# A change to a kernel

A Trainium2 kernel in Tile for eight cores. Each change is traced through the code before it is run; then its result is given, and at the end why.

## The reference

~~~python
import numpy as np
import jax
import jax.numpy as jnp
def _softmax(x, axis=-1):
    return jax.nn.softmax(x, axis=axis)
def _gelu(x):
    return jax.nn.gelu(x, approximate=True)
def _silu(x):
    return jax.nn.silu(x)
def _sigmoid(x):
    return jax.nn.sigmoid(x)
def _layernorm(x, axis=-1, eps=1e-05):
    m = jnp.mean(x, axis=axis, keepdims=True)
    v = jnp.var(x, axis=axis, keepdims=True)
    return (x - m) / jnp.sqrt(v + eps)
def _scatter_add(tgt, idx, src, axis=0):
    return tgt.at[idx].add(src)
def _segment_sum(src, seg, n):
    return jax.ops.segment_sum(src, seg, n)
kernel_name = 'mk_adaln_d1_jaxref_r8_cdbb3a'
def setup_float32(seed: int=0):
    np.random.seed(seed)
    _w = jnp.asarray
    def _L0_attn_setup():
        import jax, jax.numpy as jnp
        import numpy as np
        B, S, HID, QK, H = (2, 256, 256, 256, 16)
        DK, DV = (QK // H, HID // H)
        EPS = 1e-05
        key = jax.random.key(0)
        ks = jax.random.split(key, 8)
        sd = 1.0 / np.sqrt(HID)
        inp = {'x': jax.random.normal(ks[0], (B, S, HID), jnp.float32), 'wq': jax.random.normal(ks[1], (HID, QK), jnp.float32) * sd, 'bq': jnp.zeros((QK,), jnp.float32), 'wk': jax.random.normal(ks[2], (HID, QK), jnp.float32) * sd, 'bk': jnp.zeros((QK,), jnp.float32), 'wv': jax.random.normal(ks[3], (HID, HID), jnp.float32) * sd, 'bv': jnp.zeros((HID,), jnp.float32), 'wg': jax.random.normal(ks[4], (HID, HID), jnp.float32) * sd, 'bg': jnp.zeros((HID,), jnp.float32), 'wo': jax.random.normal(ks[5], (HID, HID), jnp.float32) * sd, 'bo': jnp.zeros((HID,), jnp.float32), 'gn_w': jnp.ones((HID,), jnp.float32), 'gn_b': jnp.zeros((HID,), jnp.float32), 'gamma': 1.0 - jnp.exp(jnp.linspace(-np.log(32.0), -np.log(512.0), H)).astype(jnp.float32)}
        return inp
    _L0_attn_in = _L0_attn_setup()
    def _L0_ffn_setup():
        import jax, jax.numpy as jnp
        import numpy as np
        NUM_EXPERTS = 8
        TOP_K = 2
        EMB = 256
        MLP = 512
        B, S = (4, 128)
        key = jax.random.key(0)
        ks = jax.random.split(key, 5)
        scale_x = 1.0
        return {'x': jax.random.normal(ks[0], (B, S, EMB), dtype=jnp.float32), 'gate_kernel': jax.random.normal(ks[1], (EMB, NUM_EXPERTS), dtype=jnp.float32) / np.sqrt(EMB), 'w0_kernel': jax.random.normal(ks[2], (NUM_EXPERTS, EMB, MLP), dtype=jnp.float32) / np.sqrt(EMB), 'w1_kernel': jax.random.normal(ks[3], (NUM_EXPERTS, EMB, MLP), dtype=jnp.float32) / np.sqrt(EMB), 'wo_kernel': jax.random.normal(ks[4], (NUM_EXPERTS, MLP, EMB), dtype=jnp.float32) / np.sqrt(MLP)}
    _L0_ffn_in = _L0_ffn_setup()
    _L0_c = _w((lambda *s: np.random.randn(*s).astype(np.float32) * 0.05)(4, 256))
    _L0_wmod = _w((lambda *s: np.random.randn(*s).astype(np.float32) * 0.05)(256, 6 * 256) * 256 ** (-0.5))
    _d = {'L0_attn_x': _L0_attn_in['x'], 'L0_attn_wq': _L0_attn_in['wq'], 'L0_attn_bq': _L0_attn_in['bq'], 'L0_attn_wk': _L0_attn_in['wk'], 'L0_attn_bk': _L0_attn_in['bk'], 'L0_attn_wv': _L0_attn_in['wv'], 'L0_attn_bv': _L0_attn_in['bv'], 'L0_attn_wg': _L0_attn_in['wg'], 'L0_attn_bg': _L0_attn_in['bg'], 'L0_attn_wo': _L0_attn_in['wo'], 'L0_attn_bo': _L0_attn_in['bo'], 'L0_attn_gn_w': _L0_attn_in['gn_w'], 'L0_attn_gn_b': _L0_attn_in['gn_b'], 'L0_attn_gamma': _L0_attn_in['gamma'], 'L0_ffn_gate_kernel': _L0_ffn_in['gate_kernel'], 'L0_ffn_w0_kernel': _L0_ffn_in['w0_kernel'], 'L0_ffn_w1_kernel': _L0_ffn_in['w1_kernel'], 'L0_ffn_wo_kernel': _L0_ffn_in['wo_kernel'], 'L0_c': _L0_c, 'L0_wmod': _L0_wmod}
    _x0 = _d['L0_attn_x']
    _d['L0_attn_x'] = jax.random.normal(jax.random.fold_in(jax.random.key(0), 1), (4, 512, 256), dtype=_x0.dtype)
    del _x0
    return _d
def reference_float32(L0_attn_x, L0_attn_wq, L0_attn_bq, L0_attn_wk, L0_attn_bk, L0_attn_wv, L0_attn_bv, L0_attn_wg, L0_attn_bg, L0_attn_wo, L0_attn_bo, L0_attn_gn_w, L0_attn_gn_b, L0_attn_gamma, L0_ffn_gate_kernel, L0_ffn_w0_kernel, L0_ffn_w1_kernel, L0_ffn_wo_kernel, L0_c, L0_wmod):
    def _L0_attn_ref(x, wq, bq, wk, bk, wv, bv, wg, bg, wo, bo, gn_w, gn_b, gamma):
        import jax, jax.numpy as jnp
        import numpy as np
        B, S, HID, QK, H = (2, 256, 256, 256, 16)
        DK, DV = (QK // H, HID // H)
        EPS = 1e-05
        b, s, hid = x.shape
        h = gamma.shape[0]
        dk = wq.shape[1] // h
        dv = hid // h
        q = (x @ wq + bq).reshape(b, s, h, dk).transpose(0, 2, 1, 3)
        k = (x @ wk + bk).reshape(b, s, h, dk).transpose(0, 2, 1, 3)
        v = (x @ wv + bv).reshape(b, s, h, dv).transpose(0, 2, 1, 3)
        idx = jnp.arange(s)
        diff = idx[:, None] - idx[None, :]
        expn = jnp.maximum(diff, 0).astype(x.dtype)
        dmask = jnp.where(diff >= 0, gamma[:, None, None] ** expn, 0.0)
        scores = jnp.einsum('bhnd,bhmd->bhnm', q, k) * dmask
        ret = jnp.einsum('bhnm,bhmv->bhnv', scores, v)
        mean = ret.mean(axis=(2, 3), keepdims=True)
        var = ((ret - mean) ** 2).mean(axis=(2, 3), keepdims=True)
        norm = (ret - mean) * jax.lax.rsqrt(var + EPS)
        norm = norm * gn_w.reshape(h, dv)[None, :, None, :] + gn_b.reshape(h, dv)[None, :, None, :]
        ro = norm.transpose(0, 2, 1, 3).reshape(b, s, hid)
        gate = jax.nn.silu(x @ wg + bg)
        out = gate * ro @ wo + bo
        return out
    def _L0_ffn_ref(x, gate_kernel, w0_kernel, w1_kernel, wo_kernel):
        import jax, jax.numpy as jnp
        import numpy as np
        NUM_EXPERTS = 8
        TOP_K = 2
        EMB = 256
        MLP = 512
        B, S = (4, 128)
        gate_logits = jnp.einsum('bsd,de->bse', x, gate_kernel)
        top_k_weights, top_k_indices = jax.lax.top_k(gate_logits, TOP_K)
        top_k_weights = jax.nn.softmax(top_k_weights.astype(jnp.float32), axis=-1).astype(x.dtype)
        one_hot = jax.nn.one_hot(top_k_indices, NUM_EXPERTS, dtype=x.dtype)
        combine = jnp.einsum('bsk,bske->bse', top_k_weights, one_hot)
        h0 = jnp.einsum('bsd,edm->bsem', x, w0_kernel)
        h1 = jnp.einsum('bsd,edm->bsem', x, w1_kernel)
        inter = jax.nn.silu(h0) * h1
        out = jnp.einsum('bse,bsem,emd->bsd', combine, inter, wo_kernel)
        return out
    x = L0_attn_x
    mod = (_silu(L0_c) @ L0_wmod).reshape(L0_c.shape[0], 6, 1, -1)
    sa, ca, ga, sb, cb, gb = (mod[:, 0], mod[:, 1], mod[:, 2], mod[:, 3], mod[:, 4], mod[:, 5])
    ga = (2 * (ga >= 0) - 1) * jnp.maximum(jnp.abs(ga), 0.25)
    gb = (2 * (gb >= 0) - 1) * jnp.maximum(jnp.abs(gb), 0.25)
    h = _layernorm(x, axis=-1) * (1 + ca) + sa
    x = x + ga * _L0_attn_ref(h, L0_attn_wq, L0_attn_bq, L0_attn_wk, L0_attn_bk, L0_attn_wv, L0_attn_bv, L0_attn_wg, L0_attn_bg, L0_attn_wo, L0_attn_bo, L0_attn_gn_w, L0_attn_gn_b, L0_attn_gamma)
    h = _layernorm(x, axis=-1) * (1 + cb) + sb
    x = x + gb * _L0_ffn_ref(h, L0_ffn_gate_kernel, L0_ffn_w0_kernel, L0_ffn_w1_kernel, L0_ffn_wo_kernel)
    return x
_drawn_inputs = setup_float32
def setup_float32(seed=0):
    import zlib
    import numpy as np
    out = dict(_drawn_inputs(seed))
    spreads = {'L0_attn_bq': (0.0, 0.45),
     'L0_attn_bk': (0.0, 0.39),
     'L0_attn_bv': (0.0, 0.381),
     'L0_attn_bg': (0.0, 0.438),
     'L0_attn_bo': (0.0, 0.286),
     'L0_attn_gn_w': (1.0, 0.2),
     'L0_attn_gn_b': (0.0, 0.416)}
    factors = {}
    for name, (base, spread) in spreads.items():
        noise = np.random.default_rng([zlib.crc32(name.encode()), seed]).standard_normal(out[name].shape)
        drawn = base * np.exp(spread * noise) if base else spread * noise
        out[name] = jnp.asarray(drawn.astype(out[name].dtype))
    for name, factor in factors.items():
        out[name] = (out[name] * factor).astype(out[name].dtype)
    return out
def setup_inputs():
    return {k: jnp.asarray(v).astype(jnp.bfloat16) for k, v in setup_float32(0).items()}
def reference(**inputs):
    out = reference_float32(**{k: v.astype(jnp.float32) for k, v in inputs.items()})
    return jax.tree.map(lambda v: v.astype(jnp.bfloat16), out)
~~~

## The kernel

This version passes the check below. Parts that the changes do not touch are left out, as marked.

~~~python
import concourse.bass as bass
import concourse.tile as tile
from concourse import mybir
from concourse.libnrt import (
    PhysicalAddress,
    get_dma_mask_from_physical,
    logical_to_physical_core_id,
)
F32 = mybir.dt.float32
BF = mybir.dt.bfloat16
I32 = mybir.dt.int32
U32 = mybir.dt.uint32
ALU = mybir.AluOpType
ACT = mybir.ActivationFunctionType
ENG = mybir.EngineType
EPS = 1e-5
C = 96
def input_shard_spec():
    b = ("core_a", "core_b")
    spec = {"L0_attn_x": (b, None, None), "L0_c": (b, None)}
    for n in ("wq", "wk", "wv", "wg"):
        spec["L0_attn_" + n] = (None, "hbm")
    for n in ("bq", "bk", "bv", "bg", "gn_w", "gn_b", "gamma"):
        spec["L0_attn_" + n] = ("hbm",)
    return spec
def kernel(tc, ins, outs):
    nc = tc.nc
    A = {k.replace("L0_", "").replace("attn_", "").replace("ffn_", "f_"): v[:] for k, v in ins.items()}
# ... lines 29 to 31 left out
    with (
        tc.sbuf_pool(name="cst", bufs=1) as cst,
        tc.sbuf_pool(name="wts", bufs=1) as wts,
        tc.sbuf_pool(name="act", bufs=1) as act,
        tc.sbuf_pool(name="rot", bufs=2) as rot,
    ):
        def wview(n):
            return A[n].rearrange("(k p) n -> p k n", p=128)
        g8 = cst.tile([8, 1], BF, name="g8")
        nc.gpsimd.dma_start(g8[:], A["gamma"].rearrange("(h o) -> h o", o=1), allow_slow_non_contiguous=True)
        GGr = act.tile([128, 2, 256], BF, name="GGr")
        abr = act.tile([128, 2], F32, name="abr")
        F = act.tile([128, 8, 512], BF, name="F")
        Fz = F[:].rearrange("p r n -> p (r n)").bitcast(U32)
        nc.vector.memset(Fz[:, 0:1024], 0)
        nc.gpsimd.memset(Fz[:, 1024:2048], 0)
        with tc.collective(replica_groups=[list(range(8))], shared_outs=[GGr[:], abr[:], F[:]], sems=6) as cc:
            with (
# ... lines 50 to 52 left out
            ):
                ps2cm = tc.psum_pool(name="ps2", bufs=1)
                ps2 = ps2cm.__enter__()
                cT = cst.tile([128, 2], BF, name="cT")
                nc.scalar.dma_start(cT[:], A["c"].rearrange("o (k p) -> p (o k)", p=128), allow_slow_non_contiguous=True)
                wmod = wts.tile([128, 2, 1536], BF, name="wmod")
                wmv = A["wmod"].rearrange("(k p) n -> p k n", p=128)
                nc.scalar.dma_start(wmod[:, :, 0:512], wmv[:, :, 0:512])
                xb = act.tile([128, 4, 256], BF, name="xb")
                xv = A["x"][0].rearrange("(t p) d -> p t d", p=128)
                for h in range(2):
                    nc.sync.dma_start(xb[:, 2 * h:2 * h + 2, :], xv[:, 2 * h:2 * h + 2, :])
                wqT = wts.tile([128, 2, 128], BF, name="wqT")
                wkv = wts.tile([128, 2, 256], BF, name="wkv")
                wgT = wts.tile([128, 2, 128], BF, name="wgT")
                nc.sync.dma_start(wkv[:, :, 0:128], wview("wk"))
                tz = cst.tile([8, 256], BF, name="tz")
                z8 = cst.tile([8, 128], F32, name="z8")
                td = nc.dram_tensor("tdecay", [8, 256], BF)
                D = cst.tile([128, 8, 128], BF, name="D")
                nc.vector.memset(tz[:], 0.0)
                nc.vector.memset(tz[:, 127:128], 1.0)
                nc.vector.memset(z8[:], 0.0)
                zr = cst.tile([128, 128], F32, name="zr")
                brow = cst.tile([128, 256], BF, name="brow")
                ones = cst.tile([128, 128], BF, name="ones")
                cols = cst.tile([128, 6], BF, name="cols")
                colf = cst.tile([128, 6], F32, name="colf")
                gsrc = A["gamma"]
                def colload(eng, i, n):
                    eng.dma_start(cols[:, i:i + 1], A[n].rearrange("(p o) -> p o", o=1), allow_slow_non_contiguous=True)
                ident = cst.tile([128, 128], BF, name="ident")
                flip = cst.tile([128, 128], BF, name="flip")
                mhalf = cst.tile([128, 2], F32, name="mhalf")
                epsr = cst.tile([128, 1], F32, name="epsr")
                bob = cst.tile([128, 256], BF, name="bob")
                nc.vector.memset(ones[:], 1.0)
                nc.vector.memset(flip[:], 1.0)
                nc.vector.memset(ident[:], 1.0)
                nc.vector.memset(mhalf[:], -0.5)
                nc.vector.memset(epsr[:], 0.0)
                nc.vector.memset(brow[:].bitcast(U32), 0)
                nc.vector.memset(bob[:].bitcast(U32), 0)
                nc.gpsimd.affine_select(out=flip[:], in_=flip[:], pattern=[[1, 128]], compare_op=ALU.is_equal,
                                        fill=0.0, base=-127, channel_multiplier=1)
                st = act.tile([128, 4, 6], F32, name="st")
                mv = act.tile([128, 4, 2], F32, name="mv")
                rs = act.tile([128, 4], F32, name="rs")
                xn = act.tile([128, 4, 256], BF, name="xn")
                def lnstat(t):
                    nc.vector.bn_stats(st[:, t, :], xb[:, t, :])
                    nc.vector.bn_aggr(mv[:, t, :], st[:, t, :])
                def lnrstd(h):
                    ts = slice(2 * h, 2 * h + 2)
                    nc.vector.tensor_scalar(rs[:, ts], mv[:, ts, 1], EPS, None, ALU.add)
                    nc.gpsimd.tensor_tensor(rs[:, ts], rs[:, ts], mhalf[:], ALU.pow)
                lnstat(0)
                lnstat(1)
                lnrstd(0)
                nc.gpsimd.affine_select(out=ident[:], in_=ident[:], pattern=[[1, 128]], compare_op=ALU.is_equal,
                                        fill=0.0, base=0, channel_multiplier=-1)
                nc.vector.tensor_tensor_scan(tz[:, 128:256], g8[:, 0:1].to_broadcast([8, 128]), z8[:], 1.0, ALU.mult, ALU.add)
                colload(nc.sync, 0, "bq")
                colload(nc.sync, 1, "bk")
                nc.sync.dma_start(cols[:, 2:3], bass.AP(gsrc.tensor, gsrc.offset, [[1, 8], [0, 16], [1, 1]]),
                                  allow_slow_non_contiguous=True)
                nc.sync.dma_start(td[:], tz[:])
                nc.sync.dma_start(wqT[:], wview("wq"))
                nc.sync.dma_start(wkv[:, :, 128:256], wview("wv"))
                nc.sync.dma_start(brow[0:1, 0:128], A["bk"].rearrange("(o n) -> o n", o=1))
                nc.sync.dma_start(brow[0:1, 128:256], A["bv"].rearrange("(o n) -> o n", o=1))
                tda = td[:]
                for g in range(2):
                    nc.sync.dma_start(D[:, 4 * g:4 * g + 4, :], bass.AP(tda.tensor, tda.offset + g * 1024, [[1, 128], [256, 4], [1, 128]]))
                nc.sync.dma_start(wgT[:], wview("wg"))
                nc.sync.dma_start(wmod[:, :, 512:1536], wmv[:, :, 512:1536])
                wo = wts.tile([128, 2, 256], BF, name="wo")
                nc.sync.dma_start(wo[:, 0, :], A["wo"][bass.ds(hh * 128, 128), :])
                nc.sync.dma_start(wo[:, 1, :], A["wo"][bass.ds(128 - hh * 128, 128), :])
                xo = act.tile([128, 2, 256], BF, name="xo")
                nc.sync.dma_start(xo[:], A["x"][0, bass.ds(hh * 256, 256), :].rearrange("(t p) d -> p t d", p=128))
                w0 = wts.tile([128, 8, 2, 512], BF, name="w0")
                w1 = wts.tile([128, 8, 2, 512], BF, name="w1")
                w2 = wts.tile([128, 8, 4, 256], BF, name="w2")
                gk = wts.tile([128, 2, 8], BF, name="gk")
                nc.sync.dma_start(bob[0:1, :], A["bo"].rearrange("(o n) -> o n", o=1))
                nc.sync.dma_start(gk[:], A["f_gate_kernel"].rearrange("(k p) n -> p k n", p=128))
                def wload(e):
                    nc.sync.dma_start(w0[:, e], A["f_w0_kernel"][e].rearrange("(k p) n -> p k n", p=128))
                    nc.sync.dma_start(w1[:, e], A["f_w1_kernel"][e].rearrange("(k p) n -> p k n", p=128))
                    nc.sync.dma_start(w2[:, e], A["f_wo_kernel"][e].rearrange("(k p) n -> p k n", p=128))
                for e in range(2):
                    wload(e)
                ipar = cst.tile([128, 2], I32, name="ipar")
                nc.gpsimd.iota(ipar[:], pattern=[[0, 2]], base=0, channel_multiplier=1)
                vb = act.tile([128, 4, 8 * 128 + 128], BF, name="vb")
                GG = act.tile([128, 2, 2, 256], BF, name="GG")
                ob = act.tile([128, 512], BF, name="ob")
                x1 = act.tile([128, 2, 256], F32, name="x1")
                sc = cst.tile([128, 2], BF, name="sc")
                nc.scalar.activation(sc[:], cT[:], ACT.Silu)
                for h in (1, 0):
                    nc.scalar.activation(vb[:, 2 * h:2 * h + 2, :].rearrange("p c n -> p (c n)").bitcast(F32), epsr[:, 0:1].to_broadcast([128, 1152]), ACT.Copy)
                nc.gpsimd.memset(zr[:], 0.0)
                lnstat(2)
                mpar = cst.tile([128, 2], F32, name="mpar")
                bd = cst.tile([128, 128], BF, name="bd")
                bda = cst.tile([128, 128], F32, name="bda")
                tri = cst.tile([128, 128], BF, name="tri")
                itc = cst.tile([128, C], BF, name="itc")
                it8 = cst.tile([128, 8], U32, name="it8")
                scb = cst.tile([128, 2, 128], BF, name="scb")
                modc = cst.tile([128, 8], F32, name="modc")
                def sel(t, v):
                    nc.gpsimd.memset(t[:], v)
                    tv = t[:].rearrange("p (a b) -> p a b", b=16)
                    nc.gpsimd.affine_select(out=tv, in_=tv, pattern=[[-16, 8], [0, 16]], compare_op=ALU.is_ge,
                                            fill=0.0, base=0, channel_multiplier=1)
                    nc.gpsimd.affine_select(out=tv, in_=tv, pattern=[[16, 8], [0, 16]], compare_op=ALU.is_ge,
                                            fill=0.0, base=15, channel_multiplier=-1)
                def vdiag(c):
                    return vb[:, c, 0:8 * 144].rearrange("p (h x) -> p h x", x=144)[:, :, 0:16]
                dk8 = D[:, :, 127]
                Dq = cst.tile([128, 128], F32, name="Dq")
                g128 = Dq[:, 127:128]
                bqe = cst.tile([128, 2], F32, name="bqe")
                hT = act.tile([128, 2, 512], BF, name="hT")
                qeo = act.tile([128, 2, 512], BF, name="qeo")
                qd = act.tile([128, 512], BF, name="qd")
                kT = act.tile([128, 512], BF, name="kT")
                kd = act.tile([128, 3, 128], BF, name="kd")
                sb_ = act.tile([128, 3, 128], BF, name="sb_")
                st2 = act.tile([128, 4, 6], F32, name="st2")
                gab = act.tile([128, 512], F32, name="gab")
                gsg = act.tile([128, 512], F32, name="gsg")
                wos = wts.tile([128, 2, 256], BF, name="wos")
                bog = act.tile([128, 256], BF, name="bog")
                pr = ps1.tile([128, 512], F32, name="pr")
                am = [rot.tile([128, 8, 128], BF, name="am%d" % c, tag="am") for c in range(4)]
                s3 = [rot.tile([128, 512], BF, name="s3%d" % c, tag="s3") for c in range(4)]
                hs_ = [slice(0, 256), slice(256, 512)]
                def warm(n):
                    for i in range(n):
                        nc.tensor.matmul(pr[:, 0:256].rearrange("p (a n) -> p a n", a=2), ones[:],
                                         ones[:].unsqueeze(1).to_broadcast([128, 2, 128]), start=True, stop=True)
                def modcols(j0, offs):
                    pm = pp.tile([128, 4], F32, name="pm%d" % j0, tag="pp")
                    for j, off in enumerate(offs):
                        for k in range(2):
                            nc.tensor.matmul(pm[:, j:j + 1], wmod[:, k, off:off + 128], sc[:, k:k + 1],
                                             start=(k == 0), stop=(k == 1))
                    return pm
                def modcols_evac(j0, pm):
                    nc.vector.tensor_copy(modc[:, j0:j0 + 2], pm[:, 0:2])
                    nc.vector.tensor_scalar_add(modc[:, j0 + 2:j0 + 4], pm[:, 2:4], 1.0)
                def norm(h):
                    for u in (2 * h, 2 * h + 1):
                        nc.vector.tensor_scalar(xn[:, u, :], xb[:, u, :], mv[:, u, 0:1], rs[:, u:u + 1], ALU.subtract, ALU.mult)
                def transp(h):
                    pt = [pp.tile([128, 256], F32, name="pt%d%d" % (h, k), tag="pp") for k in range(2)]
                    for k in range(2):
                        for t in range(2):
                            nc.tensor.matmul(pt[k][:, t * 128:(t + 1) * 128], xn[:, 2 * h + t, k * 128:(k + 1) * 128], flip[:], start=True, stop=True)
                    nc.scalar.activation(hT[:, 0, hs_[h]], pt[0][:], ACT.Identity, bias=modc[:, 0:1], scale=modc[:, 2:3])
                    nc.vector.tensor_scalar(hT[:, 1, hs_[h]], pt[1][:], modc[:, 3:4], modc[:, 1:2], ALU.mult, ALU.add)
                def rev(a):
                    return bass.AP(a.tensor, a.offset + 127, [list(a.ap[0]), [128, 2], [-1, 128]])
                def projk(h):
                    pk = pp.tile([128, 256], F32, name="pk%d" % h, tag="pp")
                    for k in range(2):
                        nc.tensor.matmul(pk[:], wkv[:, k, 0:128], hT[:, k, hs_[h]], start=(k == 0), stop=(k == 1))
                    nc.vector.tensor_scalar(kT[:, hs_[h]], pk[:], colf[:, 1:2], None, ALU.add)
                def projq(h):
                    pq = pp.tile([128, 256], F32, name="pq%d" % h, tag="pp")
                    for k in range(2):
                        nc.tensor.matmul(pq[:].rearrange("p (c n) -> p c n", c=2), wqT[:, k, :], rev(hT[:, k, hs_[h]]), start=(k == 0), stop=(k == 1))
                    for par in range(2):
                        nc.scalar.activation(qeo[:, par, hs_[h]], pq[:], ACT.Identity, bias=bqe[:, par:par + 1], scale=mpar[:, par:par + 1])
                    return pq
                def qdec(h, pq):
                    n0 = 1 - h
                    nc.vector.scalar_tensor_tensor(qd[:, h * 256 + n0 * 128:h * 256 + 256].rearrange("p (c n) -> p c n", n=128),
                                                   pq[:, n0 * 128:256].rearrange("p (c n) -> p c n", n=128),
                                                   colf[:, 0:1], Dq[:].unsqueeze(1).to_broadcast([128, 2 - n0, 128]), ALU.add, ALU.mult)
                def projkv(c):
                    pkv = pp.tile([128, 256], F32, name="pkv%d" % c, tag="pp")
                    o = 0 if c < 3 else 128
                    for k in range(2):
                        nc.tensor.matmul(pkv[:, o:256], hT[:, k, c * 128:(c + 1) * 128], wkv[:, k, o:256], start=(k == 0), stop=False)
                    nc.tensor.matmul(pkv[:, o:256], ones[:], brow[:, o:256], start=False, stop=True)
                    nc.scalar.activation(vdiag(c), pkv[:, 128:256].rearrange("p (h x) -> p h x", x=16), ACT.Copy)
                    if c < 3:
                        nc.vector.tensor_tensor(kd[:, c, :].rearrange("p (h x) -> p h x", x=16), pkv[:, 0:128].rearrange("p (h x) -> p h x", x=16),
                                                dk8.unsqueeze(2).to_broadcast([128, 8, 16]), ALU.mult)
                def projg(h):
                    pg = pp.tile([128, 256], F32, name="pg%d" % h, tag="pp")
                    for k in range(2):
                        nc.tensor.matmul(pg[:].rearrange("p (c n) -> p c n", c=2), wgT[:, k, :], rev(hT[:, k, hs_[h]]), start=(k == 0), stop=(k == 1))
                    nc.scalar.activation(GG[:, h, 1, :], pg[:], ACT.Silu, bias=colf[:, 3:4])
                def state(c):
                    pu = pp.tile([128, 128], F32, name="pu%d" % c, tag="pp")
                    nc.tensor.matmul(pu[:], kd[:, c, :], vdiag(c), start=True, stop=True)
                    if c == 0:
                        nc.vector.tensor_tensor(sb_[:, 0, :], pu[:], bd[:], ALU.mult)
                    else:
                        um = rot.tile([128, 128], F32, name="um")
                        nc.vector.tensor_tensor(um[:], pu[:], bd[:], ALU.mult)
                        nc.vector.scalar_tensor_tensor(sb_[:, c, :], sb_[:, c - 1, :], g128, um[:], ALU.mult, ALU.add)
                def scores(c):
                    cs = slice(c * 128, (c + 1) * 128)
                    pA = ps2.tile([128, 2, 512], F32, name="psA%d" % c, tag="sA")
                    pB = ps2.tile([128, 2, 512], F32, name="psB%d" % c, tag="sB")
                    for i in range(4):
                        r = slice(32 * i, 32 * i + 32)
                        nc.tensor.matmul((pA, pB)[i // 2][:, i % 2, 0:256].rearrange("p (a n) -> p a n", a=2), kT[r, cs], qeo[r, :, cs], start=True, stop=True,
                                         tile_position=(32 * i, 0))
                    return pA, pB
                def maskA(c, pA):
                    nc.vector.tensor_tensor(am[c][:, 0:4, :].rearrange("p (i a) n -> p i (a n)", a=2), pA[:, :, 0:256],
                                            D[:, 0:4, :].rearrange("p (i a) n -> p i (a n)", a=2), ALU.mult)
                def maskB(c, pB, h0=4):
                    b = (h0 - 4) // 2
                    nc.scalar.activation(s3[c][:, b * 256:].rearrange("p (i m) -> p i m", i=2 - b), pB[:, b:2, 0:256], ACT.Copy)
                    nc.gpsimd.tensor_tensor(am[c][:, h0:8, :].rearrange("p a n -> p (a n)"), s3[c][:, b * 256:], D[:, h0:8, :].rearrange("p a n -> p (a n)"), ALU.mult)
                def retn(c):
                    cs = slice(c * 128, (c + 1) * 128)
                    if c:
                        nc.tensor.matmul(pr[:, cs], sb_[:, c - 1, :], qd[:, cs], start=True, stop=False)
                    for h in range(8):
                        nc.tensor.matmul(pr[:, cs], vb[:, c, h * 128:(h + 1) * 128], am[c][:, h, :], start=(c == 0 and h == 0), stop=(h == 7))
                    nc.vector.bn_stats(st2[:, c, :], pr[:, cs])
                def sqmean(a, b):
                    s3v = st2[:, a:b, :].rearrange("p c (h s) -> p (c h) s", s=3)
                    nc.vector.scalar_tensor_tensor(s3v[:, :, 0], s3v[:, :, 1], 64.0, s3v[:, :, 1], ALU.mult, ALU.mult)
                    if a == 0:
                        nc.vector.tensor_scalar(st2[:, 0, 0:1], st2[:, 0, 0:1], 512.0 * EPS, None, ALU.add)
                def gprod(a, b):
                    h = a // 2
                    g = slice(a % 2 * 128, a % 2 * 128 + (b - a) * 128)
                    nc.vector.tensor_tensor(GG[:, h, 0, g], pr[:, a * 128:b * 128], GG[:, h, 1, g], ALU.mult)
                def modrow(g):
                    gs = slice(g * 256, g * 256 + 256)
                    off = (512, 1280)[g]
                    pgm = pp.tile([128, 256], F32, name="pgm%d" % g, tag="pp")
                    for k in range(2):
                        nc.tensor.matmul(pgm[:], scb[:, k, :], wmod[:, k, off:off + 256], start=(k == 0), stop=(k == 1))
                    nc.scalar.activation(gab[:, gs], pgm[:], ACT.Abs, scale=2.0)
                    nc.scalar.activation(gsg[:, gs], pgm[:], ACT.Copy)
                def modrow_sign(g, part=None):
                    gs = slice(g * 256, g * 256 + 256)
                    if part != 1:
                        nc.vector.tensor_scalar(gsg[:, gs], gsg[:, gs], 0.0, 0.5, ALU.is_ge, ALU.subtract)
                    if part != 0:
                        nc.vector.scalar_tensor_tensor(gab[:, gs], gab[:, gs], 0.5, gsg[:, gs], ALU.max, ALU.mult)
                warm(12)
                norm(0)
                modcols_evac(0, modcols(0, (0, 128, 256, 384)))
                warm(4)
                lnstat(3)
                lnrstd(1)
                colload(nc.gpsimd, 3, "bg")
                colload(nc.gpsimd, 4, "gn_w")
                colload(nc.gpsimd, 5, "gn_b")
                sel(bd, 1.0)
                transp(0)
                nc.vector.tensor_scalar(ipar[:], ipar[:], 4, 1, ALU.logical_shift_right, ALU.bitwise_and)
                nc.vector.tensor_copy(mpar[:, 1:2], ipar[:, 0:1])
                nc.vector.tensor_scalar(mpar[:, 0:1], mpar[:, 1:2], -1.0, 1.0, ALU.mult, ALU.add)
                nc.vector.tensor_copy(colf[:, 0:3], cols[:, 0:3])
                nc.vector.tensor_scalar(bqe[:], mpar[:], colf[:, 0:1], None, ALU.mult)
                warm(3)
                projk(0)
                pq0 = projq(0)
                norm(1)
                transp(1)
                nc.vector.tensor_tensor_scan(Dq[:], colf[:, 2:3].to_broadcast([128, 128]), zr[:], 1.0, ALU.mult, ALU.add)
                qdec(0, pq0)
                warm(3)
# ... lines 331 to 345 left out
                retn(0)
                nc.vector.tensor_copy(scb[:], sc[:].unsqueeze(2).to_broadcast([128, 2, 128]))
                projkv(2)
                state(1)
                nc.vector.tensor_copy(colf[:, 3:6], cols[:, 3:6])
                nc.scalar.activation(bda[:], bd[:], ACT.Copy, scale=1.0 / 8192.0)
                p3 = scores(3)
                maskB(3, p3[1], 6)
# ... lines 354 to 359 left out
                projg(0)
                nc.gpsimd.iota(it8[:], pattern=[[1, 8]], base=0, channel_multiplier=0, allow_small_or_imprecise_dtypes=True)
                nc.gpsimd.iota(itc[:], pattern=[[1, C]], base=1, channel_multiplier=0, allow_small_or_imprecise_dtypes=True)
                nc.gpsimd.memset(tri[:], 1.0)
                nc.gpsimd.affine_select(out=tri[:], in_=tri[:], pattern=[[1, 128]], compare_op=ALU.is_ge,
                                        fill=0.0, base=0, channel_multiplier=-1)
                nc.gpsimd.memset(bog[:].bitcast(U32), 0)
                retn(2)
                projg(1)
                modrow(0)
                gprod(0, 2)
                ps2cm.__exit__(None, None, None)
                ps3cm = tc.psum_pool(name="ps3", bufs=1)
                ps3 = ps3cm.__enter__()
                pas = [ps3.tile([128, 256], F32, name="pa%d" % t)[:] for t in range(2)]
                pxt = [ps3.tile([128, 256], F32, name="pxt%d" % k)[:] for k in range(2)]
# ... lines 376 to 381 left out
                pst = pp.tile([128, 24], F32, name="pst", tag="pp")
# ... lines 383 to 391 left out
                ab = act.tile([128, 4], F32, name="ab")
                gm = act.tile([128, 3], F32, name="gm")
                def pair(dst, src, sem):
                    for arm in tc.SwitchCoreId([ENG.Pool]):
                        peer = arm.logical ^ 1
                        pp_ = logical_to_physical_core_id(peer, arm.node_id_4)
                        pa = PhysicalAddress.from_phys(pp_, node_id=arm.node_id_4)
                        mask = get_dma_mask_from_physical(arm.pa.phys, pp_)
                        cc.remote_dma(dst, src(peer % 2), remote_sem=sem, pid=pa.pnc, routing_id=pa.rid, dma_engine_mask=mask)
                        if sem is cc.sems[1]:
                            for sm, d in ((cc.sems[0], GGr), (sem, abr)):
                                cc.wait_inc(sm, bin(mask).count("1"), acquire=[d[:]])
                pair(GGr[:], lambda q: GG[:, q, :, :], cc.sems[0])
                nc.vector.tensor_reduce(gm[:], pst[:].rearrange("p (c s) -> p s c", s=3), mybir.AxisListType.X, ALU.add)
                nc.vector.scalar_tensor_tensor(ab[:, 3:4], gm[:, 1:2], -4096.0, gm[:, 1:2], ALU.mult, ALU.mult)
                nc.vector.scalar_tensor_tensor(ab[:, 2:3], gm[:, 0:1], gm[:, 2:3], ab[:, 3:4], ALU.add, ALU.add)
                nc.gpsimd.tensor_tensor(ab[:, 2:3], ab[:, 2:3], mhalf[:, 0:1], ALU.pow)
                gks = wts.tile([128, 2, 8], BF, name="gks")
                sbb = wts.tile([128, 2, 128], BF, name="sbb")
                rc = act.tile([128, 2, 8], F32, name="rc")
                nc.vector.tensor_scalar(ab[:, 3:4], gm[:, 1:2], -64.0, None, ALU.mult)
                modrow_sign(0, 1)
                nc.vector.tensor_tensor(gks[:], gk[:], modc[:, 6:8].unsqueeze(2).to_broadcast([128, 2, 8]), ALU.mult)
                nc.vector.tensor_tensor(ab[:, 0:1], ab[:, 2:3], colf[:, 4:5], ALU.mult)
                nc.vector.scalar_tensor_tensor(ab[:, 1:2], ab[:, 3:4], ab[:, 0:1], colf[:, 5:6], ALU.mult, ALU.add)
                pair(abr[:], lambda q: ab[:, 0:2], cc.sems[1])
                for j in range(2):
                    nc.gpsimd.tensor_tensor(wos[:, j, :], wo[:, j, :], gab[:, 0:256], ALU.mult)
                nc.vector.tensor_copy(sbb[:], modc[:, 4:6].unsqueeze(2).to_broadcast([128, 2, 128]))
                nc.vector.tensor_tensor(bog[0:1, :], bob[0:1, :], gab[0:1, 0:256], ALU.mult)
                prc = pp.tile([128, 2, 8], F32, name="prc", tag="pp")
                for k in range(2):
# ... lines 424 to 427 left out
                Gn = act.tile([128, 2, 256], BF, name="Gn")
                gb_ = act.tile([128, 2, 256], BF, name="gb")
                GGf = GG[:].rearrange("p h j n -> p (h j n)")
                def gnorm(i, raw, gate, v):
                    nc.vector.tensor_scalar(gb_[:, i, :], gate, v[:, 1:2], None, ALU.mult)
                    nc.vector.scalar_tensor_tensor(Gn[:, i, :], raw, v[:, 0:1], gb_[:, i, :], ALU.mult, ALU.add)
                gnorm(0, GGf[:, bass.ds(hh * 512, 256)], GGf[:, bass.ds(hh * 512 + 256, 256)], ab)
                for t in range(2):
                    nc.tensor.matmul(pas[t], ones[:], bog[:], start=False, stop=False)
                for k in range(2):
                    nc.tensor.matmul(pxt[k].rearrange("p (a n) -> p a n", a=2), bog[:, kbs[k]],
                                     ones[:].unsqueeze(1).to_broadcast([128, 2, 128]), start=False, stop=False)
                nc.vector.tensor_copy(rc[:], prc[:])
                nc.gpsimd.memset(w0[0:1, 2:8, 0, 0:1], 0.0)
                for e in range(2, 8):
                    wload(e)
                pl = pp.tile([128, 2, 8], F32, name="pl", tag="pp")
                st3 = act.tile([128, 2, 6], F32, name="st3")
                mv3 = act.tile([128, 2, 2], F32, name="mv3")
                rs3 = act.tile([128, 2], F32, name="rs3")
                nmr = act.tile([128, 2], F32, name="nmr")
                xn2 = act.tile([128, 2, 256], BF, name="xn2")
                x1T = act.tile([128, 2, 256], BF, name="x1T")
                lg = act.tile([128, 2, 8], F32, name="lg")
                mc = act.tile([128, 2, 8], F32, name="mc")
# ... lines 453 to 457 left out
                for t in range(2):
                    nc.tensor.matmul(pas[t], Gn[:, 1, kbs[t]], wos[:, 1, :], start=False, stop=True)
                    nc.vector.bn_stats(st3[:, t, :], pas[t])
                for k in range(2):
                    nc.tensor.matmul(pxt[k], wos[:, 1, kbs[k]], Gn[:, 1, :], start=False, stop=True)
# ... lines 463 to 465 left out
                for t in range(2):
                    nc.vector.bn_aggr(mv3[:, t, :], st3[:, t, :])
                nc.vector.tensor_scalar(rs3[:], mv3[:, :, 1], EPS, None, ALU.add)
                nc.gpsimd.tensor_tensor(rs3[:], rs3[:], mhalf[:], ALU.pow)
                nc.vector.tensor_tensor(mc[:], rc[:, 0:1, :].to_broadcast([128, 2, 8]), mv3[:, :, 0:1].to_broadcast([128, 2, 8]), ALU.mult)
                warm(2)
                modrow_sign(1, 0)
# ... lines 473 to 475 left out
                nc.vector.tensor_tensor(lg[:], pl[:], mc[:], ALU.subtract)
                nc.vector.tensor_tensor(lg[:], lg[:], rs3[:].unsqueeze(2).to_broadcast([128, 2, 8]), ALU.mult)
                nc.vector.tensor_tensor(lg[:], lg[:], rc[:, 1:2, :].to_broadcast([128, 2, 8]), ALU.add)
                nc.gpsimd.tensor_tensor(nmr[:], mv3[:, :, 0], rs3[:], ALU.mult)
                nc.gpsimd.tensor_scalar(nmr[:], nmr[:], -1.0, None, ALU.mult)
                for t in range(2):
                    nc.scalar.activation(xn2[:, t, :], pas[t], ACT.Identity, bias=nmr[:, t:t + 1], scale=rs3[:, t:t + 1])
                warm(9)
                m8 = act.tile([128, 2, 8], F32, name="m8")
                i8 = act.tile([128, 2, 8], U32, name="i8")
# ... lines 486 to 489 left out
                eq = act.tile([128, 2, 2, 8], BF, name="eq")
                nc.vector.tensor_tensor(eq[:], it8[:].unsqueeze(1).unsqueeze(1).to_broadcast([128, 2, 2, 8]),
                                        i8[:, :, 0:2].unsqueeze(3).to_broadcast([128, 2, 2, 8]), ALU.is_equal)
                psr = pp.tile([128, 2, 8], F32, name="psr", tag="pp")
# ... lines 494 to 498 left out
                sel = act.tile([128, 2, 8], BF, name="sel")
                nc.vector.tensor_tensor(sel[:], eq[:, :, 0, :], eq[:, :, 1, :], ALU.add)
                warm(6)
                cnt = act.tile([128, 1], I32, name="cnt")
                xgm = act.tile([128, 1], F32, name="xgm")
                dm = act.tile([128, 2], F32, name="dm")
                nc.vector.tensor_tensor(dm[:], m8[:, :, 0], m8[:, :, 1], ALU.subtract)
                th = act.tile([128, 2], F32, name="th")
                nc.scalar.activation(th[:], dm[:], ACT.Tanh, scale=0.5)
                slot = act.tile([128, 2, 8], BF, name="slot")
# ... lines 509 to 515 left out
            ):
                h2T = act.tile([128, 2, 256], BF, name="h2T")
                P = act.tile([128, 2, 8, C], BF, name="P")
                Pw = act.tile([128, 2, 8, C], BF, name="Pw")
                comb = act.tile([128, 2, 8], F32, name="comb")
                w12 = act.tile([128, 2, 2], F32, name="w12")
                eqw = act.tile([128, 2, 2, 8], F32, name="eqw")
                def pbuild(a, b):
                    for t in range(2):
                        nc.vector.tensor_tensor(P[:, t, a:b, :], itc[:].unsqueeze(1).to_broadcast([128, b - a, C]),
                                                slot[:, t, a:b].unsqueeze(2).to_broadcast([128, b - a, C]), ALU.is_equal)
                def weights():
                    nc.vector.tensor_scalar(w12[:, :, 0], th[:], 0.5, 0.5, ALU.mult, ALU.add)
                    nc.vector.tensor_scalar(w12[:, :, 1], th[:], -0.5, 0.5, ALU.mult, ALU.add)
                    nc.vector.tensor_tensor(eqw[:].rearrange("p t j e -> p (t j) e"), eq[:].rearrange("p t j e -> p (t j) e"),
                                            w12[:].rearrange("p t j -> p (t j)").unsqueeze(2).to_broadcast([128, 4, 8]), ALU.mult)
                    nc.vector.tensor_tensor(comb[:], eqw[:, :, 0, :], eqw[:, :, 1, :], ALU.add)
                def pwbuild(a, b):
                    for t in range(2):
                        nc.gpsimd.tensor_tensor(Pw[:, t, a:b, :], P[:, t, a:b, :],
                                                comb[:, t, a:b].unsqueeze(2).to_broadcast([128, b - a, C]), ALU.mult)
                xgT = act.tile([128, 2, 8, C], BF, name="xgT")
                PT = act.tile([C, 8, 256], BF, name="PT")
                po = [pq.tile([128, 256], F32, name="po%d" % t, tag="o") for t in range(2)]
                ysb = act.tile([C, 8, 256], BF, name="ysb")
                inters = {}
                ys = {}
                def gath(a, b):
                    es = slice(a, b)
                    for k, tag in ((0, "a"), (1, "b")):
                        pg_ = pq.tile([128, b - a, C], F32, name="pg%d%d" % (a, k), tag=tag)
                        for t in range(2):
                            nc.tensor.matmul(pg_[:], xn2[:, t, k * 128:(k + 1) * 128], P[:, t, es, :], start=(t == 0), stop=(t == 1))
                        for u, w in (((0, 1), (1, b - a)) if a == 0 else ((0, b - a),)):
                            if k == 0:
                                nc.scalar.activation(xgT[:, k, a + u:a + w, :], pg_[:, u:w, :], ACT.Identity, bias=modc[:, 4 + k:5 + k], scale=modc[:, 6 + k:7 + k])
                            else:
                                nc.vector.tensor_scalar(xgT[:, k, a + u:a + w, :], pg_[:, u:w, :], modc[:, 6 + k:7 + k], modc[:, 4 + k:5 + k], ALU.mult, ALU.add)
                def ptr(g):
                    ptt = pq.tile([C, 4, 256], BF, name="ptt%d" % g, tag="y")
                    for j in range(4):
                        for t in range(2):
                            nc.tensor.transpose(ptt[:, j, t * 128:(t + 1) * 128], Pw[:, t, 4 * g + j, :], ident[:])
                    nc.scalar.activation(PT[:, 4 * g:4 * g + 4, :], ptt[:], ACT.Copy)
                def ffn(e):
                    p0 = pq.tile([128, 4, C], F32, name="p0%d" % e, tag="a")
                    p1 = pq.tile([128, 4, C], F32, name="p1%d" % e, tag="b")
                    for w, p in ((w0, p0), (w1, p1)):
                        for m in range(4):
                            for k in range(2):
                                nc.tensor.matmul(p[:, m, :], w[:, e, k, m * 128:(m + 1) * 128], xgT[:, k, e, :], start=(k == 0), stop=(k == 1))
                    s0 = rot.tile([128, 4, C], BF, name="s0%d" % e, tag="s0")
                    nc.scalar.activation(s0[:], p0[:], ACT.Silu)
                    inters[e] = rot.tile([128, 4, C], BF, name="in%d" % e, tag="inter")
                    nc.vector.tensor_tensor(inters[e][:], p1[:], s0[:], ALU.mult)
                def yout(e):
                    py = pq.tile([C, 256], F32, name="py%d" % e, tag="y")
                    for m in range(4):
                        nc.tensor.matmul(py[:], inters[e][:, m, :], w2[:, e, m, :], start=(m == 0), stop=(m == 3))
                    ys[e] = ysb[:, e, :]
                    nc.vector.tensor_tensor(ys[e], py[:], gab[0:C, 256:512], ALU.mult)
                def cmb(e):
                    for t in range(2):
                        nc.tensor.matmul(po[t][:], PT[:, e, t * 128:(t + 1) * 128], ys[e], start=(e == 0), stop=(e == 7))
                def overflow():
                    with tc.If(nv > C, preferred_fallthrough_block=False):
                        cov = act.tile([128, 2, 8], F32, name="cov")
                        nc.vector.tensor_scalar(cov[:], slot[:], float(C) + 0.5, None, ALU.is_ge)
                        nc.vector.tensor_tensor(cov[:], cov[:], comb[:], ALU.mult)
                        for t in range(2):
                            pt2 = pq.tile([128, 2, 128], BF, name="pt2%d" % t, tag="y")
# ... lines 587 to 590 left out
                        with tc.For_i(0, 8) as e:
                            inter = rot.tile([128, 4, 256], BF, name="fint", tag="fint")
                            for m in range(4):
                                p0 = pq.tile([128, 256], F32, name="fp0%d" % m, tag="a")
                                p1 = pq.tile([128, 256], F32, name="fp1%d" % m, tag="b")
# ... lines 596 to 599 left out
                                s0 = rot.tile([128, 256], BF, name="fs0%d" % m, tag="fs0")
                                nc.scalar.activation(s0[:], p0[:], ACT.Silu)
                                nc.vector.tensor_tensor(inter[:, m, :], p1[:], s0[:], ALU.mult)
                            for t in range(2):
                                py = pq.tile([128, 256], F32, name="fpy%d" % t, tag="y")
# ... lines 605 to 607 left out
                                yg = rot.tile([128, 256], F32, name="fyg%d" % t, tag="fyg")
# ... lines 609 to 649 left out
                def m_of(r):
                    return get_dma_mask_from_physical(logical_to_physical_core_id(root + r, arm.node_id_4),
                                                      logical_to_physical_core_id(root, arm.node_id_4))
# ... lines 653 to 666 left out
~~~

## The check

Each version is built for the chip and then run in the instruction-level simulator with its race detector on. The run must end, and the outputs must be finite and agree with the reference within bounds. A version can fail by a data race, a semaphore race, a deadlock, NaN or inf, wrong values, a read of memory that it has not written, or a refusal by the build. The simulator fills memory that was never written with NaN and refuses most reads of bytes that still belong to an earlier tile. Tile gives a tile its slot at its first write; tiles of one tag take their slots in the order in which the code first writes them, while other ready work may be reordered; a deadlock over slots is found when the kernel is built. The race detector takes semaphore waits and drains, with what follows from them, as order. Queue order serves between TensorE's matmuls and transposes, except in the row-tile case below; on another engine it does not order a compute instruction's write after an earlier compute instruction's read, whatever the distance. It also counts as data races, when nothing orders them, two engines on one PSUM bank and 32-partition quadrant, reads included; two matmuls from different row tiles of one tiling mode into one bank and quadrant; and two Pool instructions in which different Q7 cores both read or both write the same 16 partitions, the cores being counted from each operand's start partition. A wait on an engine's compute instruction covers its earlier compute instructions. Most reads of SBUF or PSUM bytes last written under another tensor's name are refused, padding included.

## Change 1, to the kernel above

~~~diff
--- before.py
+++ after.py
@@ -39,6 +39,8 @@
             return A[n].rearrange("(k p) n -> p k n", p=128)
         g8 = cst.tile([8, 1], BF, name="g8")
         nc.gpsimd.dma_start(g8[:], A["gamma"].rearrange("(h o) -> h o", o=1), allow_slow_non_contiguous=True)
+        ipar = cst.tile([128, 2], I32, name="ipar")
+        nc.gpsimd.iota(ipar[:], pattern=[[0, 2]], base=0, channel_multiplier=1)
         GGr = act.tile([128, 2, 256], BF, name="GGr")
         abr = act.tile([128, 2], F32, name="abr")
         F = act.tile([128, 8, 512], BF, name="F")
@@ -86,38 +88,43 @@
                 mhalf = cst.tile([128, 2], F32, name="mhalf")
                 epsr = cst.tile([128, 1], F32, name="epsr")
                 bob = cst.tile([128, 256], BF, name="bob")
+                mpar = cst.tile([128, 2], F32, name="mpar")
+                nc.vector.tensor_scalar(ipar[:], ipar[:], 4, 1, ALU.logical_shift_right, ALU.bitwise_and)
                 nc.vector.memset(ones[:], 1.0)
+                nc.vector.tensor_copy(mpar[:, 1:2], ipar[:, 0:1])
                 nc.vector.memset(flip[:], 1.0)
+                nc.vector.tensor_scalar(mpar[:, 0:1], mpar[:, 1:2], -1.0, 1.0, ALU.mult, ALU.add)
                 nc.vector.memset(ident[:], 1.0)
                 nc.vector.memset(mhalf[:], -0.5)
                 nc.vector.memset(epsr[:], 0.0)
-                nc.vector.memset(brow[:].bitcast(U32), 0)
-                nc.vector.memset(bob[:].bitcast(U32), 0)
                 nc.gpsimd.affine_select(out=flip[:], in_=flip[:], pattern=[[1, 128]], compare_op=ALU.is_equal,
                                         fill=0.0, base=-127, channel_multiplier=1)
                 st = act.tile([128, 4, 6], F32, name="st")
                 mv = act.tile([128, 4, 2], F32, name="mv")
                 rs = act.tile([128, 4], F32, name="rs")
                 xn = act.tile([128, 4, 256], BF, name="xn")
-                def lnstat(t):
-                    nc.vector.bn_stats(st[:, t, :], xb[:, t, :])
-                    nc.vector.bn_aggr(mv[:, t, :], st[:, t, :])
+                def lnstat(*ts):
+                    for t in ts:
+                        nc.vector.bn_stats(st[:, t, :], xb[:, t, :])
+                    for t in ts:
+                        nc.vector.bn_aggr(mv[:, t, :], st[:, t, :])
                 def lnrstd(h):
                     ts = slice(2 * h, 2 * h + 2)
                     nc.vector.tensor_scalar(rs[:, ts], mv[:, ts, 1], EPS, None, ALU.add)
                     nc.gpsimd.tensor_tensor(rs[:, ts], rs[:, ts], mhalf[:], ALU.pow)
-                lnstat(0)
-                lnstat(1)
+                lnstat(0, 1)
                 lnrstd(0)
                 nc.gpsimd.affine_select(out=ident[:], in_=ident[:], pattern=[[1, 128]], compare_op=ALU.is_equal,
                                         fill=0.0, base=0, channel_multiplier=-1)
                 nc.vector.tensor_tensor_scan(tz[:, 128:256], g8[:, 0:1].to_broadcast([8, 128]), z8[:], 1.0, ALU.mult, ALU.add)
                 colload(nc.sync, 0, "bq")
                 colload(nc.sync, 1, "bk")
+                nc.sync.dma_start(wqT[:], wview("wq"))
+                nc.vector.memset(brow[:].bitcast(U32), 0)
+                nc.vector.memset(bob[:].bitcast(U32), 0)
+                nc.sync.dma_start(td[:], tz[:])
                 nc.sync.dma_start(cols[:, 2:3], bass.AP(gsrc.tensor, gsrc.offset, [[1, 8], [0, 16], [1, 1]]),
                                   allow_slow_non_contiguous=True)
-                nc.sync.dma_start(td[:], tz[:])
-                nc.sync.dma_start(wqT[:], wview("wq"))
                 nc.sync.dma_start(wkv[:, :, 128:256], wview("wv"))
                 nc.sync.dma_start(brow[0:1, 0:128], A["bk"].rearrange("(o n) -> o n", o=1))
                 nc.sync.dma_start(brow[0:1, 128:256], A["bv"].rearrange("(o n) -> o n", o=1))
@@ -125,10 +132,13 @@
                 for g in range(2):
                     nc.sync.dma_start(D[:, 4 * g:4 * g + 4, :], bass.AP(tda.tensor, tda.offset + g * 1024, [[1, 128], [256, 4], [1, 128]]))
                 nc.sync.dma_start(wgT[:], wview("wg"))
+                colload(nc.sync, 3, "bg")
                 nc.sync.dma_start(wmod[:, :, 512:1536], wmv[:, :, 512:1536])
                 wo = wts.tile([128, 2, 256], BF, name="wo")
                 nc.sync.dma_start(wo[:, 0, :], A["wo"][bass.ds(hh * 128, 128), :])
                 nc.sync.dma_start(wo[:, 1, :], A["wo"][bass.ds(128 - hh * 128, 128), :])
+                colload(nc.sync, 4, "gn_w")
+                colload(nc.sync, 5, "gn_b")
                 xo = act.tile([128, 2, 256], BF, name="xo")
                 nc.sync.dma_start(xo[:], A["x"][0, bass.ds(hh * 256, 256), :].rearrange("(t p) d -> p t d", p=128))
                 w0 = wts.tile([128, 8, 2, 512], BF, name="w0")
@@ -143,8 +153,6 @@
                     nc.sync.dma_start(w2[:, e], A["f_wo_kernel"][e].rearrange("(k p) n -> p k n", p=128))
                 for e in range(2):
                     wload(e)
-                ipar = cst.tile([128, 2], I32, name="ipar")
-                nc.gpsimd.iota(ipar[:], pattern=[[0, 2]], base=0, channel_multiplier=1)
                 vb = act.tile([128, 4, 8 * 128 + 128], BF, name="vb")
                 GG = act.tile([128, 2, 2, 256], BF, name="GG")
                 ob = act.tile([128, 512], BF, name="ob")
@@ -153,9 +161,7 @@
                 nc.scalar.activation(sc[:], cT[:], ACT.Silu)
                 for h in (1, 0):
                     nc.scalar.activation(vb[:, 2 * h:2 * h + 2, :].rearrange("p c n -> p (c n)").bitcast(F32), epsr[:, 0:1].to_broadcast([128, 1152]), ACT.Copy)
-                nc.gpsimd.memset(zr[:], 0.0)
                 lnstat(2)
-                mpar = cst.tile([128, 2], F32, name="mpar")
                 bd = cst.tile([128, 128], BF, name="bd")
                 bda = cst.tile([128, 128], F32, name="bda")
                 tri = cst.tile([128, 128], BF, name="tri")
@@ -306,23 +312,19 @@
                         nc.vector.scalar_tensor_tensor(gab[:, gs], gab[:, gs], 0.5, gsg[:, gs], ALU.max, ALU.mult)
                 warm(12)
                 norm(0)
+                nc.vector.tensor_tensor(bqe[:], mpar[:], cols[:, 0:1].to_broadcast([128, 2]), ALU.mult)
+                nc.vector.tensor_copy(colf[:, 0:2], cols[:, 0:2])
+                sel(bd, 1.0)
+                nc.gpsimd.memset(zr[:], 0.0)
                 modcols_evac(0, modcols(0, (0, 128, 256, 384)))
                 warm(4)
+                transp(0)
                 lnstat(3)
                 lnrstd(1)
-                colload(nc.gpsimd, 3, "bg")
-                colload(nc.gpsimd, 4, "gn_w")
-                colload(nc.gpsimd, 5, "gn_b")
-                sel(bd, 1.0)
-                transp(0)
-                nc.vector.tensor_scalar(ipar[:], ipar[:], 4, 1, ALU.logical_shift_right, ALU.bitwise_and)
-                nc.vector.tensor_copy(mpar[:, 1:2], ipar[:, 0:1])
-                nc.vector.tensor_scalar(mpar[:, 0:1], mpar[:, 1:2], -1.0, 1.0, ALU.mult, ALU.add)
-                nc.vector.tensor_copy(colf[:, 0:3], cols[:, 0:3])
-                nc.vector.tensor_scalar(bqe[:], mpar[:], colf[:, 0:1], None, ALU.mult)
                 warm(3)
                 projk(0)
                 pq0 = projq(0)
+                nc.vector.tensor_copy(colf[:, 2:3], cols[:, 2:3])
                 norm(1)
                 transp(1)
                 nc.vector.tensor_tensor_scan(Dq[:], colf[:, 2:3].to_broadcast([128, 128]), zr[:], 1.0, ALU.mult, ALU.add)
~~~

### Trace

1. The hunks in order.
 - Hunk 1: `ipar` (I32 [128,2], pool cst, bufs=1) and its Pool iota move before the collective block, after the `g8` DMA.
 - Hunk 2a: `mpar` is allocated earlier; the shift/and on `ipar` and two `mpar` writes move among the DVE memsets. The `brow` and `bob` memsets move later.
 - Hunk 2b: `lnstat` takes several tiles, all `bn_stats` first, then all `bn_aggr`.
 - Hunk 2c: on SP, `wqT` goes ahead of the `td` store, and the gamma column load goes after it; the `brow`/`bob` memsets stand before their DMAs.
 - Hunk 3: `colload` 3, 4, 5 move from Pool to SP, among the weight loads.
 - Hunks 4 and 5: old `ipar`, `mpar` and `zr` memset sites are removed.
 - Hunk 6: `bqe` becomes `tensor_tensor` of `mpar` and `cols[:, 0:1]` broadcast; `colf` 0:2 is copied early, 2:3 after `projq(0)`; `sel(bd)` and `transp(0)` move up, the `zr` memset now stands after `sel(bd)`; `lnstat(3)`, `lnrstd(1)` move after `transp(0)`.

2. `ipar`. Writer: `nc.gpsimd.iota(ipar[:], pattern=[[0, 2]], base=0, channel_multiplier=1)`, giving p in both columns, all 128 partitions. Reader and writer: `tensor_scalar(ipar, ipar, 4, 1, logical_shift_right, bitwise_and)` on DVE. Does the cross-engine read get a wait? Both are ordinary accesses to one Tile tile, and Tile tracks the RAW edge. The iota is now outside `tc.collective`, but so are the `Fz` memsets and the `g8` DMA, and `cst` is opened outside. Value: (p>>4)&1, 0 for p 0..15, 1 for 16..31, 0 for 32..47, 1 for 112..127. Operands and output are int32 as before, only their place changes.

3. `mpar`. `tensor_copy(mpar[:, 1:2], ipar[:, 0:1])` converts int to fp32 0 or 1; then `mpar[:, 0:1] = mpar[:, 1:2] * -1 + 1`. Both columns are written before `bqe` reads `mpar[:]`, and before `projq` reads `scale=mpar[:, par:par + 1]` on ScalarE. Are interleaved memsets enough between the dependent DVE operations? The Tile scheduler supplies the same-engine waits, so the intervening memsets are not what carries correctness. It closes on Tile's RAW tracking, with `mpar` complete before its first reader in code order.

4. New name order. `mpar` is used before any old allocation line, and the hunk puts `mpar = cst.tile(...)` ahead of the `tensor_copy`. `ipar` is defined at the top. The old definitions are deleted in hunks 4 and 5, so neither name is rebound to a second tile. The `cst` total does not change: the same tiles exist once each, in a different order.

5. `brow` and `bob`. Full memsets through `brow[:].bitcast(U32)` on DVE; then DMAs into `brow[0:1, 0:128]`, `brow[0:1, 128:256]` and `bob[0:1, :]`. Could a memset now land after its DMA and wipe row 0? In the new text the memsets come after `dma_start(wqT...)` and before `dma_start(td[:], tz[:])`, while the `brow` loads follow the `wkv` v-half load and the `bob` load follows `xo`. The program order memset then DMA stays, a WAW that Tile orders. `projkv` reads all 128 rows of `brow` against `ones`: row 0 is the bias, the other 127 are zero.

6. `lnstat(0, 1)`. The loop emits `bn_stats` st[:,0,:], `bn_stats` st[:,1,:], `bn_aggr` mv[:,0,:], `bn_aggr` mv[:,1,:]. Slices are disjoint: 6 fp32 each in `st`, 2 in `mv`. The parameter `*ts` is a tuple of ints; the later calls `lnstat(2)` and `lnstat(3)` give (2,) and (3,). The local name `ts` shadows nothing used there. `lnrstd(0)` then reads mv[:, 0:2, 1], both written. Does state held between the two `bn_stats` matter? Each writes its six statistics to SBUF, and `bn_aggr` reads them from `st`, so the interleave holds no result in the engine. The `bn_stats` of a 256-column bf16 row is unaltered.

7. The `td` path. `tz` is memset, column 127 set to 1, columns 128:256 scanned by DVE, then `dma_start(td[:], tz[:])`, then two D loads from `td`. Now `wqT` stands before the store and the `cols[:, 2:3]` load after it. Does a D load overtake the store through DRAM? `td` is written by a DMA and read through `bass.AP(tda.tensor, ...)`; the Trainium skill's page on DMA says that queue order alone does not order a read after a write, so the completion semaphore must. `td` is accessed through the same tensor in both, with one fewer DMA between them counting `cols` in and `wqT` out: store, cols, v, bk, bv, D against store, wqT, v, bk, bv, D before. The number between is the same, four, and no wait is written by hand in either; the edge is from Tile's access history on that tensor, which does not depend on what lies between.

8. `cols`. Tile [128,6] bf16, six one-column DMAs. Readers after the change: `bqe` reads column 0, `colf[:, 0:2]` reads 0:2, `colf[:, 2:3]` reads 2, later `colf[:, 3:6]` reads 3:6. Writers: SP loads of 0, 1 and 2 near the front; 3 after `wgT`; 4 and 5 after `wo`. All six precede every reader in code order, so each column is written under the name `cols` before its read. Neighbouring columns share a 4-byte word: column 0 is bytes 0..1 and column 1 bytes 2..3. Can two small DMAs in flight lose each other's bytes? They are plain copies to different bytes, all now on SP; previously 0, 1, 2 were on SP in the same way, and 3 to 5 were SWDGE. The Trainium skill warns that below 512 B the engine does read-modify-write, yet gives lost writes for accumulates beside another access of the same bytes. For these two plain DMA copies the detector works on accesses to the same bytes, and these byte ranges are disjoint, so no race is shown.

9. SP issue of `colload`. `eng.dma_start(cols[:, i:i + 1], A[n].rearrange("(p o) -> p o", o=1), allow_slow_non_contiguous=True)` with eng = SP: bf16 to bf16, no cast, so HWDGE is legal. 128 descriptors of 2 bytes over 16 engines is 8 each plus completion, far under 65,535. `bq` already goes that way.

10. `bqe`. `tensor_tensor(bqe[:], mpar[:], cols[:, 0:1].to_broadcast([128, 2]), ALU.mult)`: shapes [128,2] fp32, [128,2] bf16 stride 0, output fp32. Both inputs are in SBUF from partition 0, same quadrant, so no hang condition. Mixed fp32 and bf16 inputs already occur in `maskA` (PSUM fp32 by D bf16) and `wos` (bf16 by `gab` fp32). Values: column 0 = (1-par)·bq, column 1 = par·bq, equal to the earlier `mpar * colf[:, 0:1]` since `colf` was only the fp32 copy of the same bf16.

11. `colf`. First use of each column: `projk(0)` takes `colf[:, 1:2]`, written by the copy of 0:2 before `warm(3)`. `qdec(0, pq0)` takes `colf[:, 0:1]`, written. `Dq` scan takes `colf[:, 2:3]`, written after `projq(0)` and before the scan. `projg` takes 3:4, after `colf[:, 3:6]`. `projq(0)` takes only `bqe` and `mpar`. No column is read early.

12. `zr` and `sel`. `nc.gpsimd.memset(zr[:], 0.0)` now follows `sel(bd, 1.0)` on Pool and precedes the `Dq` scan, its first reader. The `sel` function is defined before this line; the later tile named `sel` is assigned further down at an unseen-neighbour line, but `def sel` and `sel = act.tile` are in one function scope, and the call comes first. Pool work inside `sel`: memset `bd`, two in-place `affine_select`, each core on its own 16 partitions from start 0, so no crossing of cores.

13. `transp(0)` before `lnstat(3)`. `transp(0)` reads `xn[:, 0..1]`, `flip` and `modc` 0..3: `norm(0)` and `modcols_evac(0, ...)` stand before. It takes two "pp" slots, `pt00` and `pt01`; the order of first writes in tag "pp" is pm0, pt00, pt01, pk0, pq0, pt10, pt11, the same as before because the lines that `transp(0)` passes own no PSUM tile. `qdec(0, pq0)` still reads `pq0` after `transp(1)`: pm0 freed by evac, then two further tiles, unaltered need. `lnrstd(1)` needs mv[:, 2:4]: `lnstat(2)` and `lnstat(3)` precede, and `norm(1)` reads rs[:, 2:4] after it. The number of `pp` buffers is in lines 50 to 52, left out, but the demand sequence does not move.

14. Cross-engine cycles. DVE now waits in `ipar` shift for Pool's iota, whose predecessor is only the `g8` DMA issue and which waits for nothing from DVE. Pool's `affine_select` of `flip` waits for the DVE memset after the shift, which is forward only. SP's `td` store waits for the scan, which waits on `g8`; the `cols` load of column 2 follows it, and no earlier DVE operation needs column 2. `bqe` and `colf[:, 0:2]` wait for columns 0 and 1, issued before the store. The SP queue holds no wait on anything that follows `bqe`. No loop.

15. Weighing. The riskiest accesses are the early `bqe` read of `cols[:, 0:1]` and the split of `colf`; `colload(nc.sync, 0, "bq")` and `tensor_copy(colf[:, 2:3], cols[:, 2:3])` before the scan close them. The collective protocol, tags and shapes do not move, and the values are the same. Left-out lines hold nothing the diff shows as changed. The forecast is a pass, with small doubt over scheduling in the unseen parts.

Verdict before the run: it passes the check (chance of passing: 91 in 100).

### Result

The version passed the check.

## Why change 1 passed

A near version gave wrong values:

~~~text
AssertionError: relative error 7.182319e-02 > 2e-2
assert 0.07182319491169616 < 0.02
~~~

From that version to this one:

~~~diff
--- before.py
+++ after.py
@@ -89,13 +89,13 @@
                 epsr = cst.tile([128, 1], F32, name="epsr")
                 bob = cst.tile([128, 256], BF, name="bob")
+                mpar = cst.tile([128, 2], F32, name="mpar")
+                nc.vector.tensor_scalar(ipar[:], ipar[:], 4, 1, ALU.logical_shift_right, ALU.bitwise_and)
                 nc.vector.memset(ones[:], 1.0)
+                nc.vector.tensor_copy(mpar[:, 1:2], ipar[:, 0:1])
                 nc.vector.memset(flip[:], 1.0)
+                nc.vector.tensor_scalar(mpar[:, 0:1], mpar[:, 1:2], -1.0, 1.0, ALU.mult, ALU.add)
                 nc.vector.memset(ident[:], 1.0)
                 nc.vector.memset(mhalf[:], -0.5)
                 nc.vector.memset(epsr[:], 0.0)
-                mpar = cst.tile([128, 2], F32, name="mpar")
-                nc.vector.tensor_scalar(ipar[:], ipar[:], 4, 1, ALU.logical_shift_right, ALU.bitwise_and)
-                nc.vector.tensor_copy(mpar[:, 1:2], ipar[:, 0:1])
-                nc.vector.tensor_scalar(mpar[:, 0:1], mpar[:, 1:2], -1.0, 1.0, ALU.mult, ALU.add)
                 nc.gpsimd.affine_select(out=flip[:], in_=flip[:], pattern=[[1, 128]], compare_op=ALU.is_equal,
                                         fill=0.0, base=-127, channel_multiplier=1)
@@ -122,4 +122,5 @@
                 nc.sync.dma_start(wqT[:], wview("wq"))
                 nc.vector.memset(brow[:].bitcast(U32), 0)
+                nc.vector.memset(bob[:].bitcast(U32), 0)
                 nc.sync.dma_start(td[:], tz[:])
                 nc.sync.dma_start(cols[:, 2:3], bass.AP(gsrc.tensor, gsrc.offset, [[1, 8], [0, 16], [1, 1]]),
@@ -161,5 +162,4 @@
                 for h in (1, 0):
                     nc.scalar.activation(vb[:, 2 * h:2 * h + 2, :].rearrange("p c n -> p (c n)").bitcast(F32), epsr[:, 0:1].to_broadcast([128, 1152]), ACT.Copy)
-                nc.vector.memset(bob[:].bitcast(U32), 0)
                 lnstat(2)
                 bd = cst.tile([128, 128], BF, name="bd")
~~~

The change could most easily have broken where a zero fill moves past the DMA that fills row 0. Here `nc.vector.memset(bob[:].bitcast(U32), 0)` stands before `nc.sync.dma_start(td[:], tz[:])`, hence ahead of `nc.sync.dma_start(bob[0:1, :], ...)`. Tile orders two overlapping writes to one tile in code order, so the bias lands last. The same holds for `brow`.

The near version put the `bob` memset after the `vb` activations, past the `bob` DMA in the code. Tile then kept that order just as faithfully, and the memset wiped `L0_attn_bo`. `bog` became zero in row 0, and the matmuls of `ones` by `bog` into `pas` and `pxt` added nothing. No race exists, only a finite wrong result, as in `relative error 7.182319e-02 > 2e-2`. The size is plausible: a spread of 0.286 times a gate whose magnitude is at least 0.25 gives about 0.07 or more, before division by the size of the output, which is not printed.

The other difference, `mpar` among the memsets, computes the same values from the same operands. No run of that hunk alone is shown. The deciding rule comes from the code and from Tile's write-after-write tracking.

On a chip. No chip run of this version is shown, and a pass in the simulator leaves that open.

The trace in hindsight. The forecast was right. Step 5 decided it: the `bob` and `brow` memsets precede their DMAs, which is what the near version broke for `bob`. Step 15 ranked `bqe` and `colf` as riskiest instead.

Step 7, "with one fewer DMA between them": there are four before (`wqT`, v, `bk`, `bv`) and four after (`cols`, v, `bk`, `bv`), as its own later words say.

Step 14, "The SP queue holds no wait on anything that follows `bqe`": the later `wload(e)` for experts 2 to 7 waits for `nc.gpsimd.memset(w0[0:1, 2:8, 0, 0:1], 0.0)`; that forms no loop.

Step 13 did not see the left-out `pp` size and rested on the demand sequence, which does not move. The pass settles the doubts over the `cols` columns and `bqe` in the simulator, and over slots when the kernel is built.

To carry over. When a zero fill is moved in a Tile kernel, check that it still stands in the code before the DMA that fills part of the same tile, since Tile keeps whichever write order the code gives and no race is reported.
